# A change to a kernel

A Trainium2 kernel in raw Bass. Each change is traced through the code before it is run; then its result is given, and at the end why.

## The inputs

The reference program's inputs, by name, type and shape:

~~~text
x: float32 [16, 1024, 512]
ctx_1024: float32 [16, 64, 512]
fside_Bx16_0: float32 [16, 16]
L0_xattn_ln1_w: float32 [512]
L0_xattn_ln1_b: float32 [512]
L0_xattn_ln2_w: float32 [512]
L0_xattn_ln2_b: float32 [512]
L0_xattn_Wq: float32 [512, 1024]
L0_xattn_Wkv: float32 [512, 2048]
L0_xattn_Wout: float32 [1024, 512]
L0_ffn_weight: float32 [512, 512]
L0_ffn_aux_weight1: float32 [512, 512]
L0_ffn_aux_weight2: float32 [512, 512]
L0_ffn_bias: float32 [512]
~~~

## The kernel

This version passes the check below. Parts that the changes do not touch are left out, as marked.

~~~python
from contextlib import ExitStack
import numpy as np
import concourse.bass as bass
from concourse import mybir
F32 = mybir.dt.float32
F32R = mybir.dt.float32r
ALU = mybir.AluOpType
ACT = mybir.ActivationFunctionType
AX_XY = mybir.AxisListType.XY
P = 128
BANK = 512
EPS = 1e-5
B, ROWS, D = 16, 1024, 512
CTX, H, DH = 64, 16, 64
INNER = H * DH
PAIRS = H // 2
DC = D // P
TPB = ROWS // P
T = B * TPB
RING = 8
SCALE = DH ** -0.5
assert DH == CTX == P // 2 and D == BANK and INNER == 2 * BANK and TPB == 8 == RING
def build(nc, x, x_turned, ctx_rows, fs_cols, ln1_w, ln1_b, ln2_w, ln2_b, wqT, wkv, wout, ffn_wT, aux1T, aux2,
          ffn_bias, ident_in, out):
    p_scratch = nc.dram_tensor("p_scratch", (2, P, INNER), F32, kind="Internal").ap()
    bias_scratch = nc.dram_tensor("bias_scratch", (B, INNER), F32, kind="Internal").ap()
    x2_scratch = nc.dram_tensor("x2_scratch", (2, P, D), F32, kind="Internal").ap()
    m_scratch = nc.dram_tensor("m_scratch", (B, DC, 2, P, BANK), F32, kind="Internal").ap()
    wst_scratch = nc.dram_tensor("wst_scratch", (PAIRS * DC, P, 2, P), F32, kind="Internal").ap()
    kv_scratch = nc.dram_tensor("kv_scratch", (2, PAIRS, P, B, CTX), F32, kind="Internal").ap()
# ... lines 31 to 33 left out
    with ExitStack() as ctx:
        def sb(name, cols, dt=F32):
            return ctx.enter_context(nc.sbuf_tensor(name, [P, cols], dt))
        def sem(name):
            return ctx.enter_context(nc.semaphore(name))
# ... lines 39 to 49 left out
        with nc.sbuf_tensor("stage_more", [P, 4 * D], F32) as stage_more:
            pass
        pT_hi, pT_lo = sb("pT_hi", INNER, F32R), sb("pT_lo", INNER, F32R)
        with nc.sbuf_tensor("bdk", [P, 8 * D], F32R) as bdk:
# ... lines 54 to 68 left out
        def carve():
            at = [0]
            def take(cols):
                at[0] += cols
                assert at[0] <= 16 * D
                return area[:, at[0] - cols:at[0]]
            return take
# ... lines 76 to 88 left out
        S = [take(INNER) for _ in range(2)]
# ... lines 90 to 92 left out
        banks = [ctx.enter_context(nc.psum_tensor(f"bank{i}", [P, BANK], F32)) for i in range(8)]
# ... lines 94 to 98 left out
        def at_least(eng, s, n):
            if not isinstance(n, int) or n > 0:
                eng.wait_ge(s, n)
        def passes(eng, ps, pairs, wait_lo=None, last=True):
            n = 0
            for sh, _, mh, ml in pairs:
                for mv in (mh, ml):
                    mm = eng.matmul(ps, sh, mv, start=(n == 0), stop=False)
                    n += 1
            if wait_lo:
                wait_lo()
            for k, (_, sl, mh, _) in enumerate(pairs):
                mm = eng.matmul(ps, sl, mh, start=False, stop=(k == len(pairs) - 1))
            return mm
        RING_W = 5
# ... lines 114 to 118 left out
        WQ, WO = pairs_of(wqT), pairs_of(wout)
# ... lines 120 to 124 left out
        WK_FIRST = len(chunks)
        chunks += [(wk_v[0, k], M0_hi, M0_lo, k * 1024, "w3") for k in range(4)]
        WQ_FIRST = len(chunks)
        chunks += [(WQ[g], M1_hi, M1_lo, g * 1024, "w3") for g in range(4)]
        chunks += [(WO[g], Wo_hi, Wo_lo, g * 1024, "k") for g in range(4)]
        CHUNKS = len(chunks)
        turn_bank, prod_ps = banks[0:4], banks[4:8]
        CTX_TILES = B * CTX // P
        pe_steps = [("mix", 0), ("mix", 1), ("turn", 0), ("turn", 1), ("w3", 0), ("w3", 1), ("turn", 2),
# ... lines 134 to 154 left out
        kv_where = lambda n: (1 - n // 16, (n // 8) % 2, n % 8)
        s_const, s_ones, s_ident, s_ln1, s_rows = (sem(n) for n in ("s_const", "s_ones", "s_ident", "s_ln1", "s_rows"))
        s_stage = [sem(f"s_stage{i}") for i in range(RING_W)]
        s_ctx = [sem(f"s_ctx{i}") for i in range(3)]
        CENTERED = {c: n for n, c in enumerate((4, 5, *range(WQ_FIRST, WQ_FIRST + 4)))}
        s_wmean = sem("s_wmean")
        s_bq, s_fold, s_fac = sem("s_bq"), sem("s_fold"), sem("s_fac")
        s_shi, s_slo = sem("s_shi"), sem("s_slo")
        s_cbn, s_cag, s_cv, s_crs, s_czw, s_cz = (sem(n) for n in ("s_cbn", "s_cag", "s_cv", "s_crs", "s_czw", "s_cz"))
        s_a12, s_w3, s_turn = ([sem(f"{n}{w}") for w in ("", "_hi", "_lo")] for n in ("s_a12", "s_w3", "s_turn"))
        s_kv, s_kvo = sem("s_kv"), sem("s_kvo")
        s_ku, s_kuh, s_kul, s_kb, s_kbo = (sem(n) for n in ("s_ku", "s_kuh", "s_kul", "s_kb", "s_kbo"))
        s_kbst = [sem(f"s_kbst{i}") for i in range(3)]
        s_kvst = [sem(f"s_kvst{i}") for i in range(2)]
        def evacuated(step, i):
            if step == "turn":
                cut = lambda y: y.rearrange("p (k r) -> p k r", k=DC)
                return [cut(y[:, :])[:, :, i * P:(i + 1) * P] for y in (N_hi, N_lo)] + [cut(turn_bank[i % 4][:])]
            hi, lo, col = (M1_hi, M1_lo, 2048) if step == "a12" else (W3_hi, W3_lo, 0)
            return [y[:, col + i * D:col + (i + 1) * D] for y in (hi, lo)] + [prod_ps[i][:]]
        sems_of = {"a12": s_a12, "w3": s_w3, "turn": s_turn}
        ctx_t = ctx_rows.rearrange("(n p) d -> n p d", p=P)
        def setup_sp(sp):
            def load_chunk(c):
                at_least(sp, s_slo, c - RING_W + 1)
                dst, src = stage[c % RING_W], chunks[c][0]
                if len(src.shape) == 3:
                    dst = dst.rearrange("p (k n) -> p k n", k=2)
                sp.dma_start(dst, src).then_inc(s_stage[c % RING_W], 16)
            def load_row(row, dst, s):
                sp.dma_start(dst, row.rearrange("(a n) -> a n", a=1).to_broadcast([P, D])).then_inc(s, 16)
            def load_ctx(i):
                sp.dma_start(ctx_in[i % 3], ctx_t[i]).then_inc(s_ctx[i % 3], 16)
            def store_bias(k):
                half, p = k // 8, k % 8
                sp.wait_ge(s_kbo, k + 1)
                for h in range(2):
                    rows = bias_scratch[half * 8:half * 8 + 8].rearrange(
                        "b (q h s k j) -> q k h b s j", q=2, h=2, s=2, k=4)[p // 4, p % 4, h:h + 1]
                    sp.dma_start(rows, bias_out[k % 3][h * DH:h * DH + 1, :].rearrange("o (b s j) -> o b s j", b=8, s=2)).then_inc(s_kbst[k % 3], 16)
            for c in range(4):
                load_chunk(c)
            load_ctx(0)
            load_row(ln1_w, ln1_w_row, s_ln1)
            load_row(ln1_b, ln1_b_row, s_ln1)
            load_ctx(1)
            sp.dma_start(ident, ident_in).then_inc(s_ident, 16)
            load_chunk(4)
            for step, i in steps:
                if step == "split" and i + RING_W < CHUNKS:
                    load_chunk(i + RING_W)
                if step == "load":
                    sp.wait_ge(s_turn[0], i - 2)
                    load_ctx(i)
                if step == "split" and i == 0:
                    load_ctx(2)
                if step == "w3" and i == 0:
                    load_row(ln2_w, ln2_w_row, s_rows)
                    load_row(ln2_b, ln2_b_row, s_rows)
                    load_row(ffn_bias, ffn_bias_row[:], s_rows)
                    sp.dma_start(fs, fs_cols).then_inc(s_rows, 16)
                if step == "kv":
                    which, half, p = kv_where(i)
                    sp.wait_ge(s_kvo, i + 1)
                    sp.dma_start(kv_scratch[which, p, :, half * 8:half * 8 + 8, :],
                                 kv_out[i % 2].rearrange("p (b j) -> p b j", b=8)).then_inc(s_kvst[i % 2], 16)
                if step == "kv" and i >= 20:
                    store_bias(i - 20)
                if step == "wst":
                    sp.wait_ge(s_slo, WQ_FIRST + i + 1)
                    for part, y in enumerate((M1_hi, M1_lo)):
                        for h in range(2):
                            own = slice(h * DH, (h + 1) * DH)
                            sp.dma_start(wst_scratch[8 * i:8 * i + 8, part * DH:(part + 1) * DH, h, :].rearrange("n e d -> e n d"),
                                         y[own, i * 1024:(i + 1) * 1024].bitcast(F32).rearrange("e (n d) -> e n d", d=P)).then_inc(s_wstw, 16)
                if step == "k0_load":
                    for q in s_kvst:
                        sp.wait_ge(q, 16 * 12)
                    sp.wait_ge(s_slo, 18)
                    sp.dma_start(k0_raw.rearrange("p (q b j) -> p q (b j)", q=PAIRS, b=2),
                                 kv_scratch[0, :, :, 0:2, :].rearrange("q p b j -> p q (b j)")).then_inc(s_k0in, 16)
                if step == "x0":
                    sp.wait_ge(s_slo, CHUNKS)
                    load_x(sp, 0, 0)
                    load_xT(sp, 0)
                    load_x(sp, 1, 1)
                    sp.wait_ge(s_wstw, 16 * 16)
                    load_wst(sp, 0)
                    load_wst(sp, 1)
            store_bias(12)
            for q in s_kvst:
                sp.wait_ge(q, 16 * 16)
            load_bias(sp, 0)
            load_xT(sp, 1)
            load_v(sp, 0)
            for k in range(8):
                dc, g = m_where(2 * k)
                for w in s_m1r:
                    sp.wait_ge(w, k + 1)
                sp.dma_start(m_scratch[1, dc, g // 2], m1_raw[k]).then_inc(s_m1w, 16)
                if k in (2, 4):
                    store_bias(12 + k // 2)
            sp.wait_ge(s_m, 16)
            load_k(sp, 0)
            load_wst(sp, 2)
            load_wst(sp, 3)
            store_bias(15)
        def setup_pool(pool):
            pool.memset(minus_half[:], -0.5).then_inc(s_const, 1)
            pool.memset(eps1[:], EPS * EPS).then_inc(s_const, 1)
            pool.memset(eps2[:], EPS).then_inc(s_const, 1)
            pool.memset(bdk[:].bitcast(F32), 0.0).then_inc(s_const, 1)
            pool.wait_ge(s_const, 3)
            for step, i in steps:
                if step == "stats":
                    pool.wait_ge(s_cv, i + 1)
                    at_least(pool, s_cz, i)
                    pool.tensor_tensor(rs1[:], var1[:], minus_half[:], ALU.pow).then_inc(s_crs, 1)
                if step == "kv" and i >= 16:
                    k = i - 16
                    pool.wait_ge(s_kuh, k + 1)
                    pool.tensor_tensor(ku_lo[k % 2][:], ku[k % 2], ku_hi[k % 2][:].bitcast(F32), ALU.subtract).then_inc(s_kul, 1)
            pow1(pool, 0)
            xT_split_lo(pool, 0)
        def bias_evacuate(act, k):
            act.wait_ge(s_kb, k + 1)
            at_least(act, s_kbst[k % 3], 32 * (k // 3))
            act.copy(bias_out[k % 3], kb_ps[k % 2][:]).then_inc(s_kbo, 1)
        def ku_split_hi(act, k):
            act.wait_ge(s_ku, k + 1)
            at_least(act, s_kb, k - 1)
            act.copy(ku_hi[k % 2][:], ku[k % 2]).then_inc(s_kuh, 1)
        def setup_act(act):
            for step, i in steps:
                if step == "split":
                    _, hi, _, col, gate = chunks[i]
                    act.wait_ge(s_stage[i % RING_W], 16 * (i // RING_W + 1))
                    if i >= WQ_FIRST and i in CENTERED:
                        act.wait_ge(s_fold, i - WQ_FIRST + 1)
                    if gate == "w3":
                        act.wait_ge(s_w3[0], 4)
                    if gate == "k":
                        act.wait_ge(s_kv, 16)
                    if i in CENTERED:
                        n = CENTERED[i]
                        if n >= 2:
                            act.wait_ge(s_turn[2], CTX_TILES)
                        rows = lambda y, k: y[:, k * D:(k + 1) * D]
                        own = hi[:, col:col + 1024]
                        for k in range(2):
                            at_least(act, s_wmean, 2 * n + k - 1)
                            act.activation(turn_bank[2 + k][:], rows(stage[i % RING_W], k), ACT.Identity, scale=-1.0 / D,
                                           accum_out=minus_mean[:, 2 * n + k:2 * n + k + 1]).then_inc(s_wmean, 1)
                        act.wait_ge(s_wmean, 2 * n + 2)
                        for k in range(2):
                            last = act.activation(rows(own, k), rows(stage[i % RING_W], k), ACT.Identity,
                                                  bias=minus_mean[:, 2 * n + k:2 * n + k + 1])
                        last.then_inc(s_shi, 1)
                    else:
                        act.copy(hi[:, col:col + 1024], stage[i % RING_W]).then_inc(s_shi, 1)
                if step in sems_of:
                    made, to_hi, _ = sems_of[step]
                    hi, _, ps = evacuated(step, i)
                    act.wait_ge(made, i + 1)
                    act.copy(hi, ps).then_inc(to_hi, 1)
                if step == "kv" and i < 16:
                    act.wait_ge(s_kv, i + 1)
                    at_least(act, s_kvst[i % 2], 16 * (i // 2))
                    act.copy(kv_out[i % 2], prod_ps[i % 4][:]).then_inc(s_kvo, 1)
                if step == "kv" and i >= 16:
                    if i >= 20:
                        bias_evacuate(act, i - 20)
                    if i < 30:
                        ku_split_hi(act, i - 16)
                if step == "k0":
                    act.wait_ge(s_k0in, 16)
                    act.wait_ge(s_const, 4)
                    act.copy(k0_diag(0, i), k0_dense(i)).then_inc(s_k0h, 1)
        def setup_dve(dve):
            dve.memset(bdv[:].bitcast(F32), 0.0).then_inc(s_ones, 1)
            dve.wait_ge(s_ones, 1)
            for half in range(2):
                own = slice(half * DH, (half + 1) * DH)
                dve.memset(bdv[own, own].bitcast(F32), 1.0).then_inc(s_ones, 1)
            for step, i in steps:
                if step == "stats":
                    at_least(dve, s_cz, i)
                    dve.wait_ge(s_ctx[i % 3], 16 * (i // 3 + 1))
                    dve.bn_stats(bn1, ctx_in[i % 3]).then_inc(s_cbn, 1)
                    dve.wait_ge(s_cbn, i + 1)
                    dve.bn_aggr(mv1, bn1).then_inc(s_cag, 1)
                    dve.wait_ge(s_cag, i + 1)
                    dve.tensor_scalar(var1[:], mv1[:, 1:2], EPS, None, ALU.add).then_inc(s_cv, 1)
                if step == "norm":
                    z = ctx_in[i % 3]
                    if i == 0:
                        dve.wait_ge(s_ln1, 2 * 16)
                    dve.scalar_tensor_tensor(out=z, in0=z, scalar=mv1[:, 0:1], in1=ln1_w_row,
                                             op0=ALU.subtract, op1=ALU.mult).then_inc(s_czw, 1)
                    dve.wait_ge(s_czw, i + 1)
                    dve.wait_ge(s_crs, i + 1)
                    dve.scalar_tensor_tensor(out=z, in0=z, scalar=rs1[:, 0:1], in1=ln1_b_row,
                                             op0=ALU.mult, op1=ALU.add).then_inc(s_cz, 1)
                if step == "split":
                    _, hi, lo, col, _ = chunks[i]
                    src = stage[i % RING_W]
                    dve.wait_ge(s_shi, i + 1)
                    if i in CENTERED:
                        for k in range(2):
                            own, c = slice(col + k * D, col + (k + 1) * D), 2 * CENTERED[i] + k
                            last = dve.scalar_tensor_tensor(out=lo[:, own], in0=src[:, k * D:(k + 1) * D],
                                                            scalar=minus_mean[:, c:c + 1], in1=hi[:, own].bitcast(F32),
                                                            op0=ALU.add, op1=ALU.subtract)
                        last.then_inc(s_slo, 1)
                    else:
                        dve.tensor_tensor(lo[:, col:col + 1024], src, hi[:, col:col + 1024].bitcast(F32),
                                          ALU.subtract).then_inc(s_slo, 1)
                if step in sems_of:
                    _, to_hi, to_lo = sems_of[step]
                    hi, lo, ps = evacuated(step, i)
                    dve.wait_ge(to_hi, i + 1)
                    dve.tensor_tensor(lo, ps, hi.bitcast(F32), ALU.subtract).then_inc(to_lo, 1)
                if step == "fold":
                    c = WQ_FIRST + i
                    src = stage[c % RING_W]
                    if i == 0:
                        dve.wait_ge(s_rows, 4 * 16)
                        dve.wait_ge(s_turn[0], CTX_TILES)
                    dve.wait_ge(s_stage[c % RING_W], 16 * (c // RING_W + 1))
                    for k in range(2):
                        at_least(dve, s_bq, 2 * i + k)
                        dve.scalar_tensor_tensor(out=ctx_in[2], in0=src[:, k * D:(k + 1) * D], scalar=1.0,
                                                 in1=ln2_b_row, op0=ALU.mult, op1=ALU.mult,
                                                 accum_out=bq[:, 2 * i + k:2 * i + k + 1]).then_inc(s_bq, 1)
                    dve.wait_ge(s_bq, 2 * i + 2)
                    v = src.rearrange("p (k n) -> p k n", k=2)
                    dve.tensor_tensor(v, v, ln2_w_row.unsqueeze(1).to_broadcast([P, 2, D]), ALU.mult).then_inc(s_fold, 1)
                if step == "factors":
                    dve.tensor_scalar(F_fac, fs, SCALE, SCALE, ALU.mult, ALU.add).then_inc(s_fac, 1)
                    dve.wait_ge(s_fac, 1)
                    v = lambda a: a.rearrange("p (b q) -> p b q", q=PAIRS)
                    dve.tensor_tensor(v(U_fac), v(F_fac), bq.unsqueeze(1).to_broadcast([P, B, PAIRS]),
                                      ALU.mult).then_inc(s_fac, 1)
                    dve.wait_ge(s_fac, 2)
                    dve.scalar_tensor_tensor(out=U_fac, in0=fs, scalar=SCALE, in1=U_fac,
                                             op0=ALU.mult, op1=ALU.add).then_inc(s_fac, 1)
                if step == "kv" and 16 <= i < 31:
                    k_scale(dve, i)
                if step == "k0":
                    dve.wait_ge(s_k0h, i + 1)
                    dve.tensor_tensor(k0_diag(1, i), k0_dense(i), k0_diag(0, i).bitcast(F32), ALU.subtract).then_inc(s_k0l, 1)
        def k_scale(dve, i):
            k = i - 16
            half, p = k // 8, k % 8
            if k == 0:
                dve.wait_ge(s_fac, 3)
                dve.wait_ge(s_turn[0], CTX_TILES)
            by_batch = lambda a: a.rearrange("p (b j) -> p b j", b=8)
            of_head = lambda a: a.rearrange("p (b q) -> p q b", q=PAIRS)[:, p, half * 8:half * 8 + 8].unsqueeze(
                2).to_broadcast([P, 8, CTX])
            dve.wait_ge(s_kv, i + 1)
            dve.wait_ge(s_kvo, i)
            at_least(dve, s_kul, k - 1)
            dve.tensor_tensor(by_batch(ku[k % 2]), by_batch(prod_ps[i % 4][:]), of_head(U_fac), ALU.mult).then_inc(s_ku, 1)
            dve.wait_ge(s_kvst[i % 2], 16 * (i // 2))
            dve.tensor_tensor(by_batch(kv_out[i % 2]), by_batch(prod_ps[i % 4][:]), of_head(F_fac),
                              ALU.mult).then_inc(s_kvo, 1)
        def bias_sums(pe, k):
            pe.wait_ge(s_ones, 3)
            pe.wait_ge(s_kul, k + 1)
            at_least(pe, s_kbo, k - 1)
            pe.matmul(kb_ps[k % 2][:], head_ones, ku_hi[k % 2][:], start=True, stop=False)
            pe.matmul(kb_ps[k % 2][:], head_ones, ku_lo[k % 2][:], start=False, stop=True).then_inc(s_kb, 1)
        def setup_pe(pe):
            for step, i in pe_steps:
                if step == "mix":
                    ks = (2 * i, 2 * i + 1)
                    st = lambda y, k: y[:, k * D + m * P:k * D + (m + 1) * P]
                    mo = lambda y, k: y[:, k * D:(k + 1) * D]
                    pe.wait_ge(s_shi, 2 * i + 2)
                    for m in range(4):
                        for k in ks:
                            pe.matmul(prod_ps[m][:], st(M0_hi, k), mo(M1_hi, k), start=(k == 0), stop=False)
                    pe.wait_ge(s_slo, 2 * i + 2)
                    for m in range(4):
                        for k in ks:
                            pe.matmul(prod_ps[m][:], st(M0_hi, k), mo(M1_lo, k), start=False, stop=False)
                            mm = pe.matmul(prod_ps[m][:], st(M0_lo, k), mo(M1_hi, k), start=False, stop=(k == 3))
                        if i == 1:
                            mm.then_inc(s_a12[0], 1)
                if step == "w3":
                    if i == 0:
                        pe.wait_ge(s_slo, 6)
                        pe.wait_ge(s_a12[2], 4)
                    st = lambda y, k: y[:, 2048 + k * D + i * P:2048 + k * D + (i + 1) * P]
                    mo = lambda y, k: y[:, 2048 + k * D:2048 + (k + 1) * D]
                    passes(pe, prod_ps[i][:], [(st(M0_hi, k), st(M0_lo, k), mo(M1_hi, k), mo(M1_lo, k))
                                               for k in range(DC)]).then_inc(s_w3[0], 1)
                if step == "turn":
                    if i == 0:
                        pe.wait_ge(s_ident, 16)
                    at_least(pe, s_turn[2], i - 3)
                    if i == 2:
                        pe.wait_ge(s_wmean, 4)
                    pe.wait_ge(s_cz, i + 1)
                    for k in range(DC):
                        tr = pe.transpose(turn_bank[i % 4][:, k * P:(k + 1) * P], ctx_in[i % 3][:, k * P:(k + 1) * P], ident)
                    tr.then_inc(s_turn[0], 1)
                if step == "kv":
                    which, half, p = kv_where(i)
                    if i == 0:
                        pe.wait_ge(s_slo, WK_FIRST)
                    if i == 16:
                        pe.wait_ge(s_slo, WQ_FIRST)
                    if i in (0, 8):
                        pe.wait_ge(s_turn[2], 4 + 4 * half)
                    if i < 4:
                        pe.wait_ge(s_w3[2], i + 1)
                    else:
                        pe.wait_ge(s_kvo, i - 3)
                    w = (Wo_hi, Wo_lo) if which else (M0_hi, M0_lo)
                    st = lambda y, k: y[:, k * INNER + p * P:k * INNER + (p + 1) * P]
                    mo = lambda y, k: y[:, k * 1024 + half * BANK:k * 1024 + (half + 1) * BANK]
                    passes(pe, prod_ps[i % 4][:], [(st(w[0], k), st(w[1], k), mo(N_hi, k), mo(N_lo, k))
                                                   for k in range(DC)]).then_inc(s_kv, 1)
                if step == "kb":
                    bias_sums(pe, i)
        two = lambda name: [sem(f"{name}{i}") for i in range(2)]
        s_xin = [sem(f"s_xin{i}") for i in range(RING)]
        s_xout = [sem(f"s_xout{i}") for i in range(RING)]
        s_kin, s_vin = sem("s_kin"), sem("s_vin")
        s_xsum1, s_mean1, s_sq1, s_var1, s_rs1 = (sem(n) for n in ("s_xsum1", "s_mean1", "s_sq1", "s_var1", "s_rs1"))
        s_xsum2, s_mean2, s_sq2, s_var2, s_rs2 = (sem(n) for n in ("s_xsum2", "s_mean2", "s_sq2", "s_var2", "s_rs2"))
        s_x2w, s_x2r, s_x2t = sem("s_x2w"), sem("s_x2r"), sem("s_x2t")
        s_xT, s_xT1 = sem("s_xT"), sem("s_xT1")
        s_xTh, s_xTl = sem("s_xTh"), sem("s_xTl")
        s_x2Th, s_x2Tl = sem("s_x2Th"), sem("s_x2Tl")
        s_sc, s_sb, s_mx, s_sub, s_ex = two("s_sc"), two("s_sb"), two("s_mx"), two("s_sub"), two("s_ex")
        s_sum, s_inv, s_p = two("s_sum"), two("s_inv"), two("s_p")
        s_pw, s_pr = two("s_pw"), sem("s_pr")
        s_pt, s_pTh, s_pTl = two("s_pt"), two("s_pTh"), two("s_pTl")
        s_o, s_x2, s_f, s_fb, s_th, s_y = (sem(n) for n in ("s_o", "s_x2", "s_f", "s_fb", "s_th", "s_y"))
        s_m, s_mh, s_ml = (sem(n) for n in ("s_m", "s_mh", "s_ml"))
        s_m1r = two("s_m1r")
        s_m1w = sem("s_m1w")
        s_k0in, s_k0h, s_k0l, s_wstw = (sem(n) for n in ("s_k0in", "s_k0h", "s_k0l", "s_wstw"))
        s_wst, s_tw_half = [sem(f"s_wst{i}") for i in range(4)], [sem(f"s_tw_half{i}") for i in range(3)]
        s_mt, s_tsum, s_tev, s_tw = sem("s_mt"), sem("s_tsum"), sem("s_tev"), sem("s_tw")
        s_land, s_lh, s_ll = sem("s_land"), sem("s_lh"), sem("s_ll")
        s_n, s_nh, s_nl = sem("s_n"), sem("s_nh"), sem("s_nl")
        s_bin = sem("s_bin")
        s_x2a, s_x2n = sem("s_x2a"), sem("s_x2n")
        s_fl, s_fbl, s_thl, s_last = (sem(n) for n in ("s_fl", "s_fbl", "s_thl", "s_last"))
        s_yl, s_bnl, s_rsl = two("s_yl"), sem("s_bnl"), sem("s_rsl")
        s_kh, s_kl = sem("s_kh"), sem("s_kl")
        s_vh, s_vp = sem("s_vh"), sem("s_vp")
        J2 = CTX // 2
        heads = lambda a: a.rearrange("p (h s k j) -> p h k s j", h=2, s=2, j=J2)
        half_of = lambda a, q: a[:, q * BANK:(q + 1) * BANK]
        H2 = H // 2
        def diag(bd, part, half):
            blocks = bd[half * DH:(half + 1) * DH, :].rearrange("p (q c) -> p q c", c=2 * P)
            return blocks[:, :, part * P + half * CTX:part * P + (half + 1) * CTX]
        def bd_cols(bd, p, part, n=1):
            return bd[:, (2 * p + part) * P:(2 * p + part + n) * P]
        def dense(y, half):
            return y[half * DH:(half + 1) * DH, :].rearrange("p (q j) -> p q j", j=CTX)
        def load_x(sp, u, r):
            at_least(sp, s_xout[r], 16 * (u // RING))
            if u in (2, 3):
                sp.wait_ge(s_m1w, 16 * 8)
            sp.dma_start(xr[r], x_t[bass.ds(u, 1), :, :].rearrange("o p d -> (o p) d")).then_inc(s_xin[r], 16)
        def load_xT(sp, u):
            if u == 1:
                sp.wait_ge(s_kul, 2 * PAIRS - 1)
            else:
                at_least(sp, s_xTl, u if u > 2 else u - 1)
            sp.dma_start(xT_in(u), xT_t[bass.ds(u, 1), :, :].rearrange("o p c -> (o p) c")).then_inc(s_xT1 if u == 1 else s_xT, 16)
        def xT_in(u):
            return S[1][:, 0:D] if u == 1 else xT
        def load_bias(sp, b):
            at_least(sp, s_sb[1], 8 * b)
            if b < 2:
                for i, w in enumerate(s_kbst):
                    sp.wait_ge(w, 32 * len(range(i, PAIRS if b == 0 else 2 * PAIRS, 3)))
            sp.dma_start(bias, bias_scratch[bass.ds(b, 1), :].to_broadcast([P, INNER])).then_inc(s_bin, 16)
        def x_loaded(eng, u, r):
            eng.wait_ge(s_xin[r], 2 * (u - r) + 16)
        def v_raw(b):
            return land[:] if b else hid
        def load_v(sp, b):
            at_least(sp, s_ll, min(8 * b + 1, T - TPB) if b else 0)
            src = kv_scratch[1].rearrange("q p b j -> b p q j")[bass.ds(b, 1)].rearrange("o p q j -> (o p) q j")
            sp.dma_start(v_raw(b).rearrange("p (q j) -> p q j", j=CTX), src).then_inc(s_vin, 16)
        def diag_lo(dve, bd, s_hi, s_done, b):
            dve.wait_ge(s_hi, b + 1)
            for half in range(2):
                last = dve.tensor_tensor(diag(bd, 1, half), dense(v_raw(b), half), diag(bd, 0, half).bitcast(F32), ALU.subtract)
            last.then_inc(s_done, 1)
        def k0_diag(part, half):
            blocks = bdk[half * DH:(half + 1) * DH, part * 2048:(part + 1) * 2048].rearrange("p (n c) -> p n c", c=P)
            return blocks[:, :, half * CTX:(half + 1) * CTX]
        def k0_dense(half):
            return k0_raw[half * DH:(half + 1) * DH, :].rearrange("p (n j) -> p n j", j=CTX)
        def v_prepare_act(act, b):
            act.wait_ge(s_vin, 16 * b + 16)
            if b == 0:
                act.wait_ge(s_kb, 2 * PAIRS)
            at_least(act, s_n, 8 * b)
            for half in range(2):
                last = act.copy(diag(bdv, 0, half), dense(v_raw(b), half))
            last.then_inc(s_vh, 1)
        m_where = lambda c: ((c // 2) % 4, 2 * (c // 8) + c % 2)
        in_pairs = lambda a: a.rearrange("p (i a j) -> p i a j", i=2, j=J2)
        def m_ps(c, b):
            return m0_ps[c % 4][:].rearrange("p (i b a j) -> p i b a j", i=2, b=2, j=J2)[:, :, b]
        def m1_part(c):
            return m1_raw[c // 2][:, (c % 2) * 2 * P:(c % 2 + 1) * 2 * P]
        def m_part(y, c, dt=F32R):
            dc, g = m_where(c)
            cols = half_of(y[:, dc * INNER:(dc + 1) * INNER].bitcast(dt), g // 2)
            return cols.rearrange("p (a k j) -> p k a j", a=4, j=J2)[:, 2 * (g % 2):2 * (g % 2) + 2]
        def m_bank_read(pe, c):
            pe.wait_ge(s_ml, c + 1)
            pe.wait_ge(s_m1r[c % 2], c // 2 + 1)
        def fold_m_pe(pe):
            pe.wait_ge(s_k0l, 2)
            for c in range(16):
# ... lines 583 to 589 left out
                for i in range(2):
                    p = 2 * g + i
                    st = lambda y: y[:, p * D + dc * P:p * D + (dc + 1) * P]
                    k_of = lambda part: bdk[:, part * 2048 + p * 2 * P:part * 2048 + (p + 1) * 2 * P]
                    ps = m0_ps[c % 4][:, i * 2 * P:(i + 1) * 2 * P]
                    pe.matmul(ps, st(M1_hi), k_of(0), start=True, stop=False)
                    pe.matmul(ps, st(M1_hi), k_of(1), start=False, stop=False)
                    mm = pe.matmul(ps, st(M1_lo), k_of(0), start=False, stop=True)
                mm.then_inc(s_m, 1)
        def m1_read(eng, c, copy):
            copy(m1_part(c).rearrange("p (i a j) -> p i a j", i=2, j=J2), m_ps(c, 1)).then_inc(s_m1r[c % 2], 1)
        def m0_act(act):
            for c in range(16):
                act.wait_ge(s_m, c + 1)
                act.copy(m_part(M0_hi, c), m_ps(c, 0)).then_inc(s_mh, 1)
                if c % 2 == 0:
                    m1_read(act, c, act.copy)
                if c in (1, 3):
                    ku_split_hi(act, 14 + c // 2)
                if c in (2, 4, 7, 12):
                    bias_evacuate(act, {2: 12, 4: 13, 7: 14, 12: 15}[c])
                if c == 11:
                    xT_split_hi(act, 0)
# ... lines 613 to 630 left out
        GROUPS = ((2, 2), (4, 4), (8, 4), (12, 4))
# ... lines 632 to 639 left out
        TILES = 4 * 32
        assert sorted(tile_at.values()) == list(range(TILES))
        def first_of_pair(t):
            return [tile_at[t, place] // 4 for place in "AC" if tile_at.get((t, place), 1) % 4 == 0]
        wst_bufs = [wst[0][:], wst[1][:], k_hi[:, 2 * P:4 * P], k_lo[:, 2 * P:4 * P]]
        def wst_at(n):
            return (n % 4, n // 4) if n < 32 else (n % 2, 8 + (n - 32) // 2)
        def load_wst(sp, n):
            if n < TILES:
                at_least(sp, s_mt, n - 3 if n < 34 else n - 1)
                i, _ = wst_at(n)
                sp.dma_start(wst_bufs[i].bitcast(F32).rearrange("p (h d) -> p h d", h=2), wst_scratch[n % 32]).then_inc(s_wst[i], 16)
        def load_k(sp, kp):
            if kp < TILES // 4:
                b0, nb = GROUPS[kp // 8]
                at_least(sp, s_kl, kp)
                if kp == 8:
                    sp.wait_ge(s_tw_half[2], 16 * halves_before(32, 2))
                for half in range(2):
                    sp.dma_start(k_raw[half * DH:(half + 1) * DH, 0:2 * nb * CTX].rearrange("e (h c) -> e h c", h=2),
                                 kv_scratch[0, kp % 8, :, b0:b0 + nb, :].rearrange("(h e) b j -> e h (b j)", h=2)).then_inc(s_kin, 16)
        def k_split_hi(act, kp):
            cols = slice(0, 2 * GROUPS[kp // 8][1] * CTX)
            act.wait_ge(s_kin, 32 * kp + 32)
            at_least(act, s_mt, 4 * kp)
            act.copy(k_hi[:, cols], k_raw[:, cols]).then_inc(s_kh, 1)
        def k_split_lo(eng, kp):
            cols = slice(0, 2 * GROUPS[kp // 8][1] * CTX)
            eng.wait_ge(s_kh, kp + 1)
            eng.tensor_tensor(k_lo[:, cols], k_raw[:, cols], k_hi[:, cols].bitcast(F32), ALU.subtract).then_inc(s_kl, 1)
        half_bufs = [evac[:, 0:2 * P], evac[:, 2 * P:4 * P], k_raw[:, 2 * P:4 * P]]
        def half_at(n):
            return n % 3 if n < 30 else n % 2
        def halves_before(n, i):
            return sum(half_at(u) == i for u in range(n))
        def tile_bufs(n):
            nb = GROUPS[n // 32][1]
            return nb, tile_ps[:], half_bufs[half_at(n)] if nb == 2 else evac[:]
        def tile_pe(pe, n):
# ... lines 679 to 686 left out
            for h in range(2):
                own = slice(h * nb * CTX, (h + 1) * nb * CTX)
                st = wst_bufs[i][:, h * P:(h + 1) * P]
                if nb == 2:
                    both = k_parts[:].rearrange("p (s c) -> p s c", s=2)[:, :, own]
                    mm = pe.matmul(half_of_tile(h), st, both, start=True, stop=True)
                else:
                    pe.matmul(ps[:, own], st, k_hi[:, own], start=True, stop=False)
                    mm = pe.matmul(ps[:, own], st, k_lo[:, own], start=False, stop=True)
            mm.then_inc(s_mt, 1)
        def half_of_tile(h):
            return tile_ps[:, h * 2 * P:(h + 1) * 2 * P].rearrange("p (s c) -> p s c", s=2)
        def tile_sum(dve, n):
            _, ps, buf = tile_bufs(n)
            dve.wait_ge(s_tev, n + 1)
            whole = buf.rearrange("p (b h j) -> p h b j", b=2, h=2)
            dve.tensor_tensor(whole, part_of_tile(0), whole, ALU.add).then_inc(s_tsum, 1)
        def part_of_tile(s):
            return tile_ps[:].rearrange("p (h s b j) -> p s h b j", h=2, s=2, b=2)[:, s]
        def tile_evacuate(act, n):
            nb, ps, buf = tile_bufs(n)
            act.wait_ge(s_mt, n + 1)
            if n == 0:
                act.wait_ge(s_kvo, 4 * PAIRS)
            if nb == 2:
                at_least(act, s_tw_half[half_at(n)], 16 * halves_before(n, half_at(n)))
            elif n == 32:
                for i in range(2):
                    act.wait_ge(s_tw_half[i], 16 * halves_before(32, i))
            else:
                act.wait_ge(s_tw, 16 * (n - 32))
            act.copy(buf.rearrange("p (b h j) -> p h b j", b=nb, h=2),
                     part_of_tile(1) if nb == 2 else ps.rearrange("p (h b j) -> p h b j", h=2, b=nb)).then_inc(s_tev, 1)
        def tile_store(sp, n):
            nb, _, buf = tile_bufs(n)
            b0, p, dc = GROUPS[n // 32][0], n % 32 // 4, n % 4
            if nb == 2:
                sp.wait_ge(s_tsum, n + 1)
            else:
                sp.wait_ge(s_tev, n + 1)
            sp.dma_start(m_scratch[b0:b0 + nb, dc, p // 4, :, (p % 4) * P:(p % 4 + 1) * P].rearrange("b d c -> d b c"),
                         buf.rearrange("p (b c) -> p b c", b=nb)).then_inc(s_tw_half[half_at(n)] if nb == 2 else s_tw, 16)
        def landed_in(t):
            if t < 6:
                return t - 1 if t else None
            return t if t < T - TPB else None
        def load_land(sp, l):
            b, j = l // 8, l % 8
            at_least(sp, s_ll, l)
            if b and j == 1:
                sp.wait_ge(s_vp, b + 1)
            if j == 0:
                if b == 0:
                    sp.wait_ge(s_m1w, 16 * 8)
            if j % 4 == 0:
                stored = 16 * (j // 4 + 1)
                if b + 1 == 2:
                    for i in range(3):
                        sp.wait_ge(s_tw_half[i], 16 * halves_before(stored, i))
                if b + 1 in (4, 8, 12):
                    sp.wait_ge(s_tw, 16 * (32 * ((b + 1) // 4 - 1) + stored))
            sp.dma_start(land[:], m_scratch[b + 1, j % 4, j // 4]).then_inc(s_land, 16)
        def m_land(y, l):
            b, j = l // 8, l % 8
            return half_of(y[(b + 1) % 2][:, (j % 4) * INNER:(j % 4 + 1) * INNER], j // 4).rearrange("p (a k j) -> p a k j", a=4, k=4)
        land_raw = land[:].rearrange("p (k a j) -> p a k j", a=4, k=4)
        def land_hi(act, l):
            b = l // 8
            act.wait_ge(s_land, 16 * l + 16)
            at_least(act, s_sc[1], 8 * b)
            if l == 0:
                act.wait_ge(s_m, 16)
                act.wait_ge(s_wstw, 16 * 16)
            act.copy(m_land(M_hi, l), land_raw).then_inc(s_lh, 1)
        def land_lo(eng, l):
            eng.wait_ge(s_lh, l + 1)
            eng.tensor_tensor(m_land(M_lo, l), land_raw, m_land(M_hi, l).bitcast(F32), ALU.subtract).then_inc(s_ll, 1)
        def fold_banks(b8):
            return fold_ps if b8 else first_fold_ps
        def fold_n_pe(pe, b8, ps, free):
            pe.wait_ge(s_vp, b8 // 8 + 1)
            use = fold_banks(b8)
            for p in ps:
                if p < len(use):
                    free(p)
                else:
                    pe.wait_ge(s_nl, b8 + p - len(use) + 1)
                mo = lambda y: y[:, p * D:(p + 1) * D]
                passes(pe, use[p % len(use)][:], [(bd_cols(bdv, p, 0), bd_cols(bdv, p, 1), mo(Wo_hi), mo(Wo_lo))]).then_inc(s_n, 1)
        def fold_n_act(act, b8, cs):
            use = fold_banks(b8)
            for c in cs:
                act.wait_ge(s_n, b8 + c + 1)
                act.copy(n_cols(N_hi, c), use[c % len(use)][:]).then_inc(s_nh, 1)
        def fold_n_dve(dve, b8, cs):
            use = fold_banks(b8)
            for c in cs:
                dve.wait_ge(s_nh, b8 + c + 1)
                dve.tensor_tensor(n_cols(N_lo, c), use[c % len(use)][:], n_cols(N_hi, c).bitcast(F32), ALU.subtract).then_inc(s_nl, 1)
        n_cols = lambda y, c: y[:, c * D:(c + 1) * D]
        def layernorm_stats(act, src, st, var, eps, s_sum, s_mean, s_sq, s_var, s_rs, u, n, mul):
            act.activation(junk_ps[:], src, ACT.Identity, accum_out=st[:, 0:1]).then_inc(s_sum, 1)
            act.wait_ge(s_sum, n)
            act.activation(st[:, 1:2], st[:, 0:1], ACT.Identity, scale=-1.0 / D).then_inc(s_mean, 1)
            act.wait_ge(s_mean, n)
            act.activation(junk_ps[:], src, ACT.Square, bias=st[:, 1:2], accum_out=st[:, 2:3]).then_inc(s_sq, 1)
            act.wait_ge(s_sq, n)
            at_least(act, s_rs, u)
            act.activation(var[:], st[:, 2:3], ACT.Identity, bias=eps[:], scale=mul / D).then_inc(s_var, 1)
        def ln1_stats(act, u, r):
            x_loaded(act, u, r)
            if u == 1:
                act.wait_ge(s_const, 3)
            layernorm_stats(act, xr[r], st1, var1, eps1, s_xsum1, s_mean1, s_sq1, s_var1, s_rs1, u, u, 1.0 + EPS)
        def pow1(pool, u):
            pool.wait_ge(s_var1, u + 1)
            at_least(pool, s_sb[1], u)
            pool.tensor_tensor(rs1[:], var1[:], minus_half[:], ALU.pow).then_inc(s_rs1, 1)
        def xT_split_hi(act, u):
            if u == 1:
                act.wait_ge(s_xT1, 16)
            else:
                act.wait_ge(s_xT, 16 * u if u else 16)
            if u == 0:
                act.wait_ge(s_kb, 2 * PAIRS)
            at_least(act, s_sc[1], u)
            act.copy(xT_hi[:], xT_in(u)).then_inc(s_xTh, 1)
        def xT_split_lo(eng, u):
            eng.wait_ge(s_xTh, u + 1)
            at_least(eng, s_sc[1], u)
            eng.tensor_tensor(xT_lo[:], xT_in(u), xT_hi[:].bitcast(F32), ALU.subtract).then_inc(s_xTl, 1)
        LAST = T - 1
        ident2, x2_apart, hid_last = evac[:, 0:P], p_moved[:, 0:D], xT
        F_last = (F_ps, O_ps)
        bn_last, mv_last = row_inv[0][:, 0:6], row_inv[0][:, 6:8]
        last_half = lambda a, h: a[:, h * (D // 2):(h + 1) * (D // 2)]
        def x2T_of(u):
            return (xT_hi, xT_lo) if u == LAST - 1 else (x2T_hi, x2T_lo)
        def F_of(u):
            return S_ps[0] if u == LAST - 1 else F_ps
        def tile_of(u):
            return 0 <= u < T
        def scores_pe(pe, t, q):
            M_hi_now, M_lo_now = M_hi[t // TPB % 2], M_lo[t // TPB % 2]
            st = lambda y, k: y[:, k * P:(k + 1) * P]
            mo = lambda y, k: y[:, k * INNER + q * BANK:k * INNER + (q + 1) * BANK]
            pe.wait_ge(s_xTh, t + 1)
            at_least(pe, s_sb[q], t)
            passes(pe, S_ps[q][:], [(st(xT_hi, k), st(xT_lo, k), mo(M_hi_now, k), mo(M_lo_now, k)) for k in range(DC)],
                   (lambda: pe.wait_ge(s_xTl, t + 1)) if q == 0 else None).then_inc(s_sc[q], 1)
        def slot_sp(sp, t, m):
            def store(place, u=t):
                if (u, place) in tile_at:
                    tile_store(sp, tile_at[u, place])
            def next_wst(place, u=t):
                if (u, place) in tile_at:
                    n = tile_at[u, place]
                    if n < 30:
                        load_wst(sp, n + 4)
                    elif n >= 32:
                        load_wst(sp, n + 2)
            def write_p(q):
                sp.wait_ge(s_p[q], t + 1)
                sp.dma_start(p_scratch[t % 2].rearrange("p (a q c) -> q p a c", a=4, q=2)[q],
                             half_of(S[t % 2], q).rearrange("p (a c) -> p a c", a=4)).then_inc(s_pw[q], 16)
            if 1 < t < T - 1:
                load_xT(sp, t + 1)
            next_wst("D", t - 1)
            if t + 2 < T:
                load_x(sp, t + 2, (t + 2) % RING)
            if t == 0:
                load_xT(sp, 2)
            if tile_of(t - 1):
                u = t - 1
                for q in range(2):
                    sp.wait_ge(s_pw[q], 16 * u + 16)
                at_least(sp, s_pt[1], u)
                for a in range(4):
                    src = p_scratch[u % 2].rearrange("(g r) (a w) -> a r g w", g=4, a=4)[a]
                    sp.dma_start(p_moved[a * J2:(a + 1) * J2, :].rearrange("p (g w) -> p g w", g=4), src).then_inc(s_pr, 16)
            store("D", t - 1)
            if t == T - TPB:
                sp.wait_ge(s_tw, 16 * (TILES - 32))
                sp.dma_start(ident2, ident_in).then_inc(s_ident, 16)
            if tile_of(t - 3) and t - 3 < LAST:
                u = t - 3
                sp.wait_ge(s_x2w, 16 * u + 16)
                at_least(sp, s_x2t, u)
                for a in range(4):
                    src = x2_scratch[u % 2].rearrange("(g r) (a c) -> a r g c", g=4, a=4)[a]
                    dst = x2_moved[a * J2:(a + 1) * J2, :].rearrange("p (g c) -> p g c", g=4)
                    sp.dma_start(dst, src).then_inc(s_x2r, 16)
            if t - 5 == LAST:
                r = LAST % RING
                for h in range(2):
                    sp.wait_ge(s_yl[h], 1)
                    sp.dma_start(last_half(out_t[LAST], h), last_half(xr[r], h)).then_inc(s_last, 16)
            elif tile_of(t - 5):
                u, r = t - 5, (t - 5) % RING
                sp.wait_ge(s_y, u + 1)
                sp.dma_start(out_t[bass.ds(u, 1), :, :].rearrange("o p d -> (o p) d"), xr[r]).then_inc(s_xout[r], 16)
            store("A")
            next_wst("A")
            for kp in first_of_pair(t):
                if t != TPB + 1:
                    load_k(sp, kp + 1)
            if m == 0 and 0 < t < T:
                load_v(sp, t // TPB)
            elif 1 < t < 6:
                load_land(sp, t)
            elif 5 < t < T - TPB - 1:
                load_land(sp, t + 1)
            if m == TPB - 1 and t + 1 < T:
                load_bias(sp, (t + 1) // TPB)
            if t < T:
                write_p(0)
            next_wst("B")
            store("B")
            if t < T:
                write_p(1)
# ... lines 907 to 922 left out
            def tile(place):
                if (t, place) in tile_at:
                    tile_pe(pe, tile_at[t, place])
# ... lines 926 to 990 left out
            def evacuate(place, u=t):
                if (u, place) in tile_at:
                    tile_evacuate(act, tile_at[u, place])
            def exp(q):
                act.wait_ge(s_sub[q], t + 1)
                s = half_of(S[t % 2], q)
                act.activation(s, s, ACT.Exp).then_inc(s_ex[q], 1)
            def pT_hi_part(q, u):
                at_least(act, s_o, u)
                act.wait_ge(s_pt[q], u + 1)
                act.copy(half_of(pT_hi, q), turned[:]).then_inc(s_pTh[q], 1)
# ... lines 1002 to 1011 left out
            def x2T_hi_part(u):
                if u == LAST:
                    act.wait_ge(s_x2n, 1)
                else:
                    act.wait_ge(s_x2t, u + 1)
                if u == LAST - 1:
                    act.wait_ge(s_sc[1], T)
                else:
                    at_least(act, s_f, min(u, LAST - 1))
                act.copy(x2T_of(u)[0][:], S_ps[1][:] if u == LAST else turned[:]).then_inc(s_x2Th, 1)
            def ln2_stats(u):
                act.wait_ge(s_x2, u + 1)
                layernorm_stats(act, xr[u % RING], st2, var2, eps2, s_xsum2, s_mean2, s_sq2, s_var2, s_rs2, u, u + 1, 1.0)
# ... lines 1025 to 1085 left out
            def read_scores(q, t=t):
                dve.wait_ge(s_sc[q], t + 1)
                if m == 0 and q == 0:
                    dve.wait_ge(s_bin, 2 * t + 16)
                if t == 0 and q == 0:
                    dve.wait_ge(s_m1w, 16 * 8)
                dve.wait_ge(s_rs1, t + 1)
                dve.scalar_tensor_tensor(out=half_of(S[t % 2], q), in0=S_ps[q][:], scalar=rs1[:, 0:1],
                                         in1=half_of(bias, q), op0=ALU.mult, op1=ALU.add).then_inc(s_sb[q], 1)
            def maximum(q, t=t):
                dve.wait_ge(s_sb[q], t + 1)
                dve.tensor_reduce(row_max[t % 2][:, q * H2:(q + 1) * H2], heads(half_of(S[t % 2], q)), AX_XY,
                                  ALU.max).then_inc(s_mx[q], 1)
            def inverse_sums(q):
                hs = slice(q * H2, (q + 1) * H2)
                dve.wait_ge(s_ex[q], t + 1)
                dve.tensor_reduce(row_sum[t % 2][:, hs], heads(half_of(S[t % 2], q)), AX_XY, ALU.add).then_inc(s_sum[q], 1)
                dve.wait_ge(s_sum[q], t + 1)
                sums = row_sum[t % 2][:, hs].rearrange("p (h k) -> p h k", h=2).unsqueeze(2).to_broadcast([P, 2, 2, 4])
                dve.reciprocal(row_inv[t % 2][:, q * H:(q + 1) * H].rearrange("p (h s k) -> p h s k", h=2, s=2),
                               sums).then_inc(s_inv[q], 1)
            def sum_tile(place, u=t):
                if tile_at.get((u, place), 32) < 32:
                    tile_sum(dve, tile_at[u, place])
            def turn(blocks, done):
                dve.transpose(turned[:].rearrange("p (k g r) -> p k g r", k=4, g=4), blocks).then_inc(done, 1)
            def turn_p(q, u):
                dve.wait_ge(s_pr, 64 * u + 64)
                turn(p_moved[:].rearrange("p (g q k j) -> p q k g j", g=4, q=2, k=4)[:, q], s_pt[q])
            def pT_lo_part(q, u):
                at_least(dve, s_o, u)
                dve.wait_ge(s_pTh[q], u + 1)
                dve.tensor_tensor(half_of(pT_lo, q), turned[:], half_of(pT_hi, q).bitcast(F32),
                                  ALU.subtract).then_inc(s_pTl[q], 1)
# ... lines 1120 to 1127 left out
            def turn_x2(u):
                dve.wait_ge(s_x2r, 64 * u + 64)
                dve.wait_ge(s_pTl[1], min(u + 3, T))
                if u == LAST - 1:
                    dve.wait_ge(s_x2Tl, u)
                turn(x2_moved[:].rearrange("p (g k j) -> p k g j", g=4, j=J2), s_x2t)
            def x2T_lo_part(u):
                hi, lo = x2T_of(u)
                dve.wait_ge(s_x2Th, u + 1)
                if u != LAST - 1:
                    at_least(dve, s_f, min(u, LAST - 1))
                dve.tensor_tensor(lo[:], S_ps[1][:] if u == LAST else turned[:], hi[:].bitcast(F32), ALU.subtract).then_inc(s_x2Tl, 1)
# ... lines 1140 to 1221 left out
            def subtract_maximum(q):
                pool.wait_ge(s_mx[q], t + 1)
                for h in range(2):
                    s = half_of(S[t % 2], q)[:, h * 256:(h + 1) * 256].rearrange("p (s k j) -> p s k j", s=2, j=J2)
                    row = row_max[t % 2][:, q * H2 + 4 * h:q * H2 + 4 * h + 4].unsqueeze(1).unsqueeze(3)
                    last = pool.tensor_tensor(s, s, row.to_broadcast([P, 2, 4, J2]), ALU.subtract)
                last.then_inc(s_sub[q], 1)
            def normalise(q):
                pool.wait_ge(s_inv[q], t + 1)
                s = half_of(S[t % 2], q).rearrange("p (c j) -> p c j", j=J2)
                inv = row_inv[t % 2][:, q * H:(q + 1) * H].unsqueeze(2).to_broadcast([P, H, J2])
                pool.tensor_tensor(s, s, inv, ALU.mult).then_inc(s_p[q], 1)
            def pow2(u):
                pool.wait_ge(s_var2, u + 1)
                at_least(pool, s_fb, u)
                pool.tensor_tensor(rs2[:], var2[:], minus_half[:], ALU.pow).then_inc(s_rs2, 1)
# ... lines 1238 to 1280 left out
        def run(eng, slot):
            for t in range(T + 5):
                slot(eng, t, t % TPB)
        with nc.Block() as block:
            @block.sync
            def _(sp):
                setup_sp(sp)
                run(sp, slot_sp)
                for r in range(RING):
                    sp.wait_ge(s_xout[r], 16 * (T // RING - (r == LAST % RING)))
                sp.wait_ge(s_last, 32)
            @block.tensor
            def _(pe):
                setup_pe(pe)
                pe.wait_ge(s_slo, CHUNKS)
                fold_m_pe(pe)
                run(pe, slot_pe)
            @block.scalar
            def _(act):
                setup_act(act)
                m0_act(act)
                run(act, slot_act)
            @block.vector
            def _(dve):
                setup_dve(dve)
                m0_dve(dve)
                run(dve, slot_dve)
            @block.gpsimd
            def _(pool):
                setup_pool(pool)
                run(pool, slot_pool)
def kernel(x, ctx_1024, fside_Bx16_0, L0_xattn_ln1_w, L0_xattn_ln1_b, L0_xattn_ln2_w, L0_xattn_ln2_b,
# ... lines 1313 to 1335 left out
    args = [nc.dram_tensor(f"{name}_dram", a.shape, mybir.dt.from_np(a.dtype), kind="ExternalInput").ap()
            for name, a in arrays.items()]
    out = nc.dram_tensor("y_dram", (B, ROWS, D), F32, kind="ExternalOutput").ap()
# ... lines 1339 to 1342 left out
~~~

## The check

Each version is built for the chip and then run in the instruction-level simulator with its race detector on. The run must end, and the outputs must be finite and agree with the reference within bounds. A version can fail by a data race, a semaphore race, a deadlock, NaN or inf, wrong values, a read of memory that it has not written, or a refusal by the build. The simulator fills memory that was never written with NaN and refuses most reads of bytes that still belong to an earlier tile.

## Change 1, to the kernel above

~~~diff
--- before.py
+++ after.py
@@ -260,11 +260,12 @@
             load_wst(sp, 3)
             store_bias(15)
         def setup_pool(pool):
+            pool.memset(bdk[:, 0:5 * P].bitcast(F32), 0.0).then_inc(s_const, 1)
             pool.memset(minus_half[:], -0.5).then_inc(s_const, 1)
             pool.memset(eps1[:], EPS * EPS).then_inc(s_const, 1)
             pool.memset(eps2[:], EPS).then_inc(s_const, 1)
-            pool.memset(bdk[:].bitcast(F32), 0.0).then_inc(s_const, 1)
-            pool.wait_ge(s_const, 3)
+            pool.memset(bdk[:, 5 * P:].bitcast(F32), 0.0).then_inc(s_const, 1)
+            pool.wait_ge(s_const, 4)
             for step, i in steps:
                 if step == "stats":
                     pool.wait_ge(s_cv, i + 1)
@@ -328,7 +329,7 @@
                         ku_split_hi(act, i - 16)
                 if step == "k0":
                     act.wait_ge(s_k0in, 16)
-                    act.wait_ge(s_const, 4)
+                    act.wait_ge(s_const, 5)
                     act.copy(k0_diag(0, i), k0_dense(i)).then_inc(s_k0h, 1)
         def setup_dve(dve):
             dve.memset(bdv[:].bitcast(F32), 0.0).then_inc(s_ones, 1)
@@ -426,6 +427,9 @@
             pe.matmul(kb_ps[k % 2][:], head_ones, ku_hi[k % 2][:], start=True, stop=False)
             pe.matmul(kb_ps[k % 2][:], head_ones, ku_lo[k % 2][:], start=False, stop=True).then_inc(s_kb, 1)
         def setup_pe(pe):
+            pe.wait_ge(s_const, 1)
+            for i in range(12):
+                pe.matmul(prod_ps[0][:], bdk[:, 0:P], bdk[:, P:5 * P], start=True, stop=True)
             for step, i in pe_steps:
                 if step == "mix":
                     ks = (2 * i, 2 * i + 1)
@@ -796,7 +800,7 @@
         def ln1_stats(act, u, r):
             x_loaded(act, u, r)
             if u == 1:
-                act.wait_ge(s_const, 3)
+                act.wait_ge(s_const, 4)
             layernorm_stats(act, xr[r], st1, var1, eps1, s_xsum1, s_mean1, s_sq1, s_var1, s_rs1, u, u, 1.0 + EPS)
         def pow1(pool, u):
             pool.wait_ge(s_var1, u + 1)
~~~

### Trace

1. The hunks in diff order.
 - `setup_pool`: a first memset of `bdk[:, 0:5 * P]` (columns 0..639) with an `s_const` increment. The old whole-tensor memset shrinks to columns 640..4095. The pool wait goes from 3 to 4.
 - `setup_act`, step `k0`: the `s_const` wait goes from 4 to 5.
 - `setup_pe`: wait `s_const` >= 1, then 12 matmuls from `bdk` into `prod_ps[0]` (`banks[4]`).
 - `ln1_stats`: the `s_const` wait goes from 3 to 4.

2. Coverage of `bdk`. It is `[P, 8 * D]`, or 4096 columns. `0:640` and `640:4096` meet with no gap or overlap, so the zeros around the diagonal blocks are complete once both memsets are done.

3. Semaphore values. Pool increments in order: 1 = `bdk` front, 2 = `minus_half`, 3 = `eps1`, 4 = `eps2`, 5 = `bdk` rest. All printed increments come from this one queue. Could value 1 be met by `minus_half` instead? The Trainium skill's GPSIMD reference says an instruction completes when all eight cores have finished, and the PSUM page calls the GpSimd queue strict FIFO. Every core does its share of the front memset before its share of the next, so the front completes first. Nothing clears the semaphore.

4. Consumers of the constants. `pool.tensor_tensor(rs1[:], var1[:], minus_half[:], ALU.pow)` needs value 2 and waits for 4. `ln1_stats` at `u == 1` needs `eps1`, value 3, and waits for 4. `eps2` is complete at 4. `act.copy(k0_diag(0, i), ...)` needs both `bdk` memsets and waits for 5. Each is at the shifted count. `m0_dve` and parts of the slots are left out; no wait on `s_const` can be read there.

5. Operands of the new matmuls. `bdk[:, 0:P]` is a 128 x 128 stationary operand and `bdk[:, P:5 * P]` is 128 x 512 moving, both F32R. The output `prod_ps[0][:]` is `[128, 512]` F32, exactly 2048 bytes, one bank. Both reads lie in columns 0..639, which the wait at 1 covers. Is F32R data written through a `.bitcast(F32)` memset usable by PE? `head_ones` appears to be another such use, but its definition is not printed; more directly, `fold_m_pe` multiplies by `k_of(0)`, all columns of a pair, including the off-diagonal zeros written by that bitcast memset. The moving and stationary element types match, so no mixed operand arises.

6. Is the concurrent second memset a conflict? PE reads 0..639, while pool writes 640..4095 of the same tensor. The byte ranges are disjoint on every partition, and that closes the overlap.

7. PSUM state. Trips 0, 5 and 11 are identical: `start=True, stop=True`, zero times zero, result 0.0. Then `mix` 0 with m = 0, k = 0 uses `start=(k == 0)`, which clears the bits and overwrites all 512 columns. So no residue enters `s_a12` data. Could ACT or DVE touch bank 4 meanwhile? Early ACT writes go to `turn_bank[2 + k]`, banks 2 and 3. Reads of `prod_ps[0]` first wait `s_a12[0]` >= 1, incremented by a later PE matmul. Matmuls complete in program order, so bank 4 is idle for the others.

8. Later writes over the columns PE reads. `k0` writes the diagonal blocks, including columns 0..63 of the lower half. Is it after the dummy reads? The chain is: PE dummies, PE `kv` matmuls with `s_kv`, ACT and DVE copies with `s_kvo`, SP stores with `s_kvst`, then `sp.wait_ge(q, 16 * 12)`, the `k0_raw` load with `s_k0in`, and `act.wait_ge(s_k0in, 16)`. In-order PE completion carries the dummies along.

9. Does another tensor share `bdk`'s bytes? It is allocated in a `with` block whose end is left out, so reuse is possible. A sharer written before the dummies finish would be the danger. However, `k_of(part)` with p = 0..7 and part = 0, 1 spans all 4096 columns, and the zeros come only from the startup memsets. Any sharer written between those memsets and `fold_m_pe` would destroy zeros that the fold reads. Sharers written after the fold are behind its reads, hence behind the PE dummies. A sharer written before the memsets would have no order with the pool's first instruction, in either version.

10. Progress. PE waits only on pool's first instruction, which waits for nothing. ACT's wait for 5 equals the total of five increments, and pool's own wait for 4 is met by instructions already issued. No cycle appears. `fold_m_pe` keeps `s_k0l`, unchanged.

11. Weighing. The added matmuls produce overwritten zeros and the count shift is consistent. The riskiest access is the early PE read of `bdk[:, 0:5 * P]`, closed by `pe.wait_ge(s_const, 1)` together with the front memset standing first. Remaining doubt lies in unseen `s_const` uses. The forecast is that the version should pass.

Verdict before the run: it passes the check (chance of passing: 91 in 100).

### Result

The version passed the check.

## Why change 1 passed

A near version failed with a data race:

~~~text
PsumBankConflict: PSUM bank conflict (core 0): Activation WRITE(bank3) and the earlier PE WRITE(bank3) both use PSUM bank 3, partitions 0-31, and nothing orders them: the earlier instruction is PE instruction #12 and engine Activation is only synchronized with PE instructions through #0.
Prior Instruction I-4424 :  PE Matmult out=[dt.float32@bank3_set:[[512, 128], [1, 512]]] in=[dt.float32r@bdk_set+128:[[4096, 128], [1, 512]], dt.float32r@bdk_set:[[4096, 128], [1, 128]]] start_tensor_calc=True stop_tensor_calc=True tile_size=(128, 128) tile_position=(0, 0) 
[cut]
~~~

From that version to this one:

~~~diff
--- before.py
+++ after.py
@@ -430,5 +430,5 @@
             pe.wait_ge(s_const, 1)
             for i in range(12):
-                pe.matmul(turn_bank[3][:], bdk[:, 0:P], bdk[:, P:5 * P], start=True, stop=True)
+                pe.matmul(prod_ps[0][:], bdk[:, 0:P], bdk[:, P:5 * P], start=True, stop=True)
             for step, i in pe_steps:
                 if step == "mix":
~~~

The place most likely to break was the output bank of the twelve new matmuls, because they run before any wait by PE on ACT. ACT also uses PSUM early: for chunk 4, the first in `CENTERED`, it writes `turn_bank[2 + k][:]`, so k = 1 writes bank 3. The printed waits before that write follow the stage load, not the dummy matmuls.

The near version sent the matmuls to `turn_bank[3][:]`. Its message names a PE `Matmult` on `bdk` and an Activation write, both in bank 3, with ACT synchronized with PE only through #0. That the ACT write is the chunk 4 activation is likely; the cut message does not print it.

This version writes `prod_ps[0][:]`, which is bank 4. The first other engine there is ACT, after `act.wait_ge(made, i + 1)` on `s_a12[0]`. That increment sits on a matmul of `mix` 1, later in PE's order, and the tensor-engine page states that matmuls complete in program order. `mix` 0 with k = 0 uses `start=(k == 0)`, which overwrites the dummy result.

The deciding rule, from the PSUM page and the message, is that two engines must not use one bank and quadrant unordered. The inputs are covered by `pe.wait_ge(s_const, 1)` and the front memset.

The trace in hindsight. The forecast was right. Step 7 decided it: it put early ACT writes in banks 2 and 3 and ordered bank 4 through `s_a12[0]`. Step 11 instead ranked the early read of `bdk` as riskiest, while the near version shows that the output bank was the edge; that is a matter of weight. 

Recounted: 640 + 3456 = 4096 columns, five `s_const` increments, waits at 4 and 5, and a 2048-byte output. Step 9 rests partly on left-out lines for who shares the bytes of `bdk`, and its claim that the zeros come "only from the startup memsets" covers printed code alone. Step 5 leaves `head_ones` open. For the simulator, the pass settles these doubts and the unseen `s_const` uses; a chip run is not run.

To carry over. When warm-up matmuls are added ahead of a kernel's first PE work, list which other engines touch the chosen PSUM bank early, and check that each is ordered after them, for example by a wait, direct or through another engine, on a later matmul of the same queue.
